# A change to a kernel

A Trainium2 kernel in raw Bass. Each change is traced through the code before it is run; then its result is given, and at the end why.

## The inputs

From the reference program:

~~~python
kernel_name = 'mk_recurrent_d1_jaxref_r2_1e5ea2'
~~~

The reference program's inputs, by name, type and shape:

~~~text
L0_attn_x: float32 [16, 1024, 512]
L0_attn_W_el: float32 [512, 24]
L0_attn_b_el: float32 [24]
L0_attn_W_le: float32 [24, 512]
L0_attn_b_le: float32 [512]
L0_ffn_router_w: float32 [8, 512]
L0_ffn_expert_weights: float32 [8, 512, 512]
~~~

## The kernel

This version passes the check below. Parts that the changes do not touch are left out, as marked.

~~~python
import math
from contextlib import ExitStack
import numpy as np
import concourse.bass as bass
from concourse import mybir
F32 = mybir.dt.float32
F16 = mybir.dt.float16
I32 = mybir.dt.int32
BF16 = mybir.dt.bfloat16
ALU = mybir.AluOpType
ACT = mybir.ActivationFunctionType
AXX = mybir.AxisListType.X
RMAX = bass.bass_isa.ReduceOp.max
P = 128
HALVES = 2
GOLAY_N, GOLAY_R = 24, 12
XS = 1024.0
CS = 16384.0
WS = 16384.0
EPS = 1e-5
INFO_W = 64
GT = 4
U = 4
FAR = 1 << 20
BLOCKS = (2, 4, 8, 16, 32)
def fourier_constants(E):
    H = E // 2
# ... lines 28 to 38 left out
    C = E // P
# ... lines 40 to 46 left out
def pair_path(NE):
    path = []
    for head in (0, *range(NE - 1, 1, -1)):
        path += [(head, b) for b in range(1, NE if head == 0 else head)]
    return path
def routing_constants(NE, cap, TB):
# ... lines 53 to 59 left out
    carry = np.tile(np.arange(TB) > 0, len(path))
# ... lines 61 to 65 left out
def build(nc, x_in, W_el, b_el, W_le, b_le, router_w, experts, consts, out):
    B, S, E = x_in.shape
    NE = experts.shape[0]
    N = B * S
    T = N // P
    C = E // P
    H = E // 2
    CH = H // P
    Q = H // 2
    TB = U * GT
    R = T // TB
    assert R == NE and Q == P
    NL = NE + GOLAY_N
    LH = 4
    NQ = NE * (NE - 1) // 2
    PATH = pair_path(NE)
    NX = NQ
    NT = NX + T
    assert NX % U == 0 and T % U == 0 and T == P
    XR = NX // U
    MR = NT // U
    TROWS = NQ * T + 2 * P
# ... lines 88 to 91 left out
    info_dram = nc.dram_tensor("token_info", (N, INFO_W), F32, kind="Internal").ap()
    info_tiles = info_dram.rearrange("(t p) w -> p t w", p=P)
    pair_tokens = nc.dram_tensor("pair_tokens", (TROWS, P), I32, kind="Internal").ap()
    pair_slots = pair_tokens.rearrange("r (c o) -> (r c) o", o=1)
    extra_dram = nc.dram_tensor("extra_sums", (NX, P, E), F32, kind="Internal").ap()
    ctx = ExitStack()
    with ctx:
        def sb(name, shape, dt=F32):
            return ctx.enter_context(nc.sbuf_tensor(name, shape, dt))
        def sem(name):
            return ctx.enter_context(nc.semaphore(name))
        w_hi = sb("w_hi", [P, NE, C, E], F16)
        w_lo = sb("w_lo", [P, NE, C, E], F16)
        arena = sb("arena", [P, 12288])
        xbuf = sb("xbuf", [P, U, GT, E])
        xT4 = sb("xT4", [P, 2, C, GT * P])
        CW = NE + 4 * NQ + NQ * TB + P + 2 + NQ + P
# ... lines 109 to 115 left out
        ident_b = sb("ident_b", [P, P], BF16)
        ident_h = sb("ident_h", [P, P], F16)
# ... lines 118 to 156 left out
        tile_tok = sb("tile_tok", [P, NT], I32)
        tile_exp = sb("tile_exp", [1, 3, P], I32)
        gidx = sb("gidx", [P, U], I32)
        sidx = sb("sidx", [P, U], I32)
# ... lines 161 to 163 left out
        inf2 = sb("inf2", [P, U, INFO_W])
        psum = ctx.enter_context(nc.psum_tensor("banks", [P, 8, 512], F32))
# ... lines 166 to 214 left out
        def two(t, i):
            return t[:, i:i + 2 * E].rearrange("p (s e) -> p s e", s=2)
        def two16(t, i):
            return t[:, i:i + E].bitcast(F16).rearrange("p (s e) -> p s e", s=2)
        x2 = xb[:, 0:U * E].rearrange("p (s e) -> p s e", s=U)
        raw2, uv2, o2, ysb2, s2, sg2 = (two(xb, U * E + 2 * E * i) for i in range(6))
        yp2 = raw2[:, :, H:E]
        t2, z2, g2 = (two(arena, 2 * E * i) for i in range(3))
        hi2, lo2 = (two16(arena, 6 * E + E * i) for i in range(2))
        hl2 = arena[:, 8 * E:10 * E].bitcast(F16).rearrange("p (s v c e) -> p s v c e", s=2, v=2, c=C)
        bT2 = arena[0:96, 10 * E:10 * E + P].bitcast(BF16).rearrange("p (s e) -> p s e", s=2)
        acc2 = two(arena, 11 * E)
        ebuf = arena[:, 13 * E:(13 + U) * E].rearrange("p (s e) -> p s e", s=U)
        v, at = {}, 0
        for name, m in (("st", 12), ("mv", 4), ("ve", 2), ("sd", 2), ("r0", 2), ("rt", 2), ("mu", 5), ("cnt", 5), ("ly", 5),
                        ("D", 1), ("wD", 1), ("a", 1), ("b", 1), ("arg", C), ("ph", C), ("s1", C), ("q1", C), ("q2", C)):
            v[name] = small[:, at:at + m]
            at += m
        v["st"] = v["st"].rearrange("p (r k) -> p r k", r=2)
        v["mv"] = v["mv"].rearrange("p (r k) -> p r k", r=2)
        def sems(names):
            return [sem(x) for x in names.split()]
        ld_x01, ld_cst, ld_small, ld_router = sems("ld_x01 ld_cst ld_small ld_router")
        ld_w = [sem(f"ld_w{i}") for i in range(LH)]
        ld_prep = sem("ld_prep")
        ld_x = [sem(f"ld_x{i}") for i in range(U)]
        dch, pch, d_ready, act_setup, filt_ready = sems("vector_chain pool_chain d_ready act_setup filt_ready")
# ... lines 242 to 254 left out
        pairs_ready, rank_mm, slot_ready, scattered, info_ready, info_stored = sems(
            "pairs_ready rank_mm slot_ready scattered info_ready info_stored")
        slot_seen, latT_seen, o_seen = sems("slot_seen latT_seen o_seen")
        prep_seen = sem("prep_seen")
        wdiff_ready, wadd_ready = sems("wdiff_ready wadd_ready")
        rows_ready, rows_loaded, rows_float, exps_mm, toks_mm, diag_ready, spread_mm, tiles_ready = sems(
            "rows_ready rows_loaded rows_float exps_mm toks_mm diag_ready spread_mm tiles_ready")
        ld_x2 = [sem(f"ld_x2_{i}") for i in range(U)]
        ld_e = [sem(f"ld_e{i}") for i in range(U)]
        stored = [sem(f"stored{i}") for i in range(2)]
        extra_stored = [sem(f"extra_stored{i}") for i in range(2)]
        inf_init, gidx_ready, sidx_ready, raw_ready, uv_ready, hi_ready, split_ready = sems(
            "inf_init gidx_ready sidx_ready raw_ready uv_ready hi_ready split_ready")
        coef_mul, coef_sum, coef_ready, x_done, x_scaled, acc_init, acc_ready = sems("coef_mul coef_sum coef_ready x_done x_scaled acc_init acc_ready")
        uvT_done, hl_ready, e_done, t_ready, z_ready, g_ready, y_done, y_copied, s_ready, sg_ready, o_ready = sems(
            "uvT_done hl_ready e_done t_ready z_ready g_ready y_done y_copied s_ready sg_ready o_ready")
        yp_ready = sem("yp_ready")
        TURN = (0, 1, 3, 5)
        block = ctx.enter_context(nc.Block())
        def after(eng, s, v):
            if isinstance(v, int) and v <= 0:
                return
            eng.wait_ge(s, v)
        def rounds(eng, count, step, head=1):
            for i in range(head):
                for k in range(U):
                    step(i, k)
            with eng.Fori(head, count - 1) as i:
                for k in range(U):
                    step(i, k)
            for k in range(U):
                step(count - 1, k, last=True)
        def main_rounds(eng, step):
            for k in range(U):
                step(XR, k)
            with eng.Fori(XR + 1, MR - 1) as i:
                for k in range(U):
                    step(i, k)
            for k in range(U):
                step(MR - 1, k, last=True)
        def first_main(i):
            return isinstance(i, int) and i == XR
        def at(i, k, ahead):
            return i + (k + ahead) // U, (k + ahead) % U
        def later_than_first(i):
            return not (isinstance(i, int) and i == 0)
        @block.sync
        def _(sp):
            sp.dma_start(x01, x_rows[0:2, :].rearrange("n e -> (n e)").partition_broadcast(P)).then_inc(ld_x01, 16)
            sp.dma_start(cst[:, :], consts).then_inc(ld_cst, 16)
            sp.dma_start(welraw, W_el.rearrange("(c p) n -> p c n", p=P)).then_inc(ld_small, 16)
            sp.dma_start(bel[:, :], b_el.partition_broadcast(P)).then_inc(ld_small, 16)
            sp.wait_ge(zeroed, 1)
            for g in range(3):
                sp.dma_start(wle[32 * g:32 * g + GOLAY_N, :], W_le).then_inc(ld_small, 16)
                sp.dma_start(wle[32 * g + GOLAY_N:32 * g + GOLAY_N + 1, :], b_le.rearrange("(a e) -> a e", a=1)).then_inc(ld_small, 16)
            sp.dma_start(rtr, router_w).then_inc(ld_router, 16)
            def load(i, k):
                after(sp, t1_done, GT * ((i - 1) * U + k + 1))
                after(sp, stats_ready, (i - 1) * U + k + 1)
                sp.dma_start(xbuf[:, k], x_tiles[:, bass.ds((i * U + k) * GT, GT), :]).then_inc(ld_x[k], 16)
            def load_for_norm(e):
                after(sp, norm_ready, e - LH + 1)
                sp.dma_start(raw[:, e % LH], experts[e].rearrange("(c p) o -> p c o", p=P)).then_inc(ld_w[e % LH], 16)
            def load_expert(e):
                after(sp, wpm_ready, e)
                sp.dma_start(prep, expert_rows[:, bass.ds(e, 1)].rearrange("p o c n -> p (o c) n")).then_inc(ld_prep, 16)
            load_for_norm(0)
            load_for_norm(1)
            load(0, 0)
            sp.wait_ge(far_ready, 1)
            sp.dma_start(pair_tokens.rearrange("(p r) c -> p (r c)", p=P), far).then_inc(far_stored, 16)
            load(0, 1)
            for e in range(2, NE):
                load_for_norm(e)
                if e < U:
                    load(0, e)
            load_expert(0)
            for k in range(U):
                load(1, k)
            load_expert(1)
            with sp.Fori(2, R) as i:
                for k in range(U):
                    load(i, k)
                load_expert(i)
            for n in range(NX):
                sp.wait_ge(acc_ready, n + 1)
                sp.dma_start(extra_dram[n], acc2[:, n % 2]).then_inc(extra_stored[n % 2], 16)
            sp.wait_ge(tiles_ready, 3)
            for b in range(2):
                sp.wait_ge(extra_stored[b], 16 * (NX // 2))
            def extra_sum(i, k, last=False):
                m = (i - XR) * U + k
                if not first_main(i):
                    sp.wait_ge(t_ready, m - U + 1)
                which = sp.value_load(tile_exp[0:1, 2, bass.ds(m, 1)], min_val=0, max_val=NX - 1)
                sp.dma_start(ebuf[:, k], extra_dram[bass.ds(which, 1)].rearrange("o p e -> p (o e)")).then_inc(ld_e[k], 16)
            main_rounds(sp, extra_sum)
        @block.gpsimd
        def _(pool):
            G = nc.gpsimd
            n = [0]
            def link(ins):
                n[0] += 1
                ins.then_inc(pch, 1)
                pool.wait_ge(pch, n[0])
# ... lines 361 to 368 left out
            G.tensor_copy(ident_b[:, :], ident[:, :])
            G.tensor_copy(ident_h[:, :], ident[:, :]).then_inc(ident_ready, 1)
            G.memset(far, FAR).then_inc(far_ready, 1)
            G.iota(tok[:, 1, :], pattern=[[P, TB]], base=-P * TB, channel_multiplier=1).then_inc(iota_ready, 1)
# ... lines 373 to 389 left out
            def scatter(i, buf=0):
                pool.wait_ge(slot_ready, i + 1)
                pool.sem_inc(slot_seen, 1)
                for t in range(TB):
                    pool.indirect_dma_start(
                        out=pair_slots, out_offset=bass.IndirectOffsetOnAxis(ap=slot[:, buf, t:t + 1], axis=0),
                        in_=tok[:, buf, t:t + 1], in_offset=None).then_inc(scattered, 16)
# ... lines 397 to 406 left out
            for h in range(2):
                pool.indirect_dma_start(out=tokT[:, h], out_offset=None, in_=pair_tokens,
                                        in_offset=bass.IndirectOffsetOnAxis(ap=trow[:, h:h + 1], axis=1)).then_inc(rows_loaded, 16)
            pool.wait_ge(info_stored, 16 * R)
            def gather(k):
                tokens = bass.IndirectOffsetOnAxis(ap=gidx[:, k:k + 1], axis=0)
                pool.indirect_dma_start(out=x2[:, k], out_offset=None, in_=x_rows, in_offset=tokens,
                                        bounds_check=N - 1, oob_is_err=False).then_inc(ld_x2[k], 16)
                pool.indirect_dma_start(out=inf2[:, k], out_offset=None, in_=info_dram, in_offset=tokens,
                                        bounds_check=N - 1, oob_is_err=False).then_inc(ld_x2[k], 16)
            def scatter_out(k):
                pool.indirect_dma_start(out=out_rows, out_offset=bass.IndirectOffsetOnAxis(ap=sidx[:, k:k + 1], axis=0),
                                        in_=o2[:, k % 2], in_offset=None,
                                        bounds_check=N - 1, oob_is_err=False).then_inc(stored[k % 2], 16)
            def extra_coef(n):
                k = n % U
                pool.wait_ge(ld_x2[k], 32 * (n // U + 1))
                after(pool, x_scaled, n - U + 1)
                c = 8 + PATH[n][1]
                G.tensor_tensor(cab[:, k, 0:1], inf2[:, k, c:c + 1], tq[:, 7, n:n + 1], ALU.mult).then_inc(coef_ready, 1)
            def main_coef(i, k):
                m = (i - XR) * U + k
                pool.wait_ge(ld_x2[k], 32 * (i + 1))
                if not (first_main(i) and k < 2):
                    pool.wait_ge(coef_sum, m - 1)
                G.tensor_tensor(ctmp[:, k % 2], onehot[:, bass.ds(m, 1)].rearrange("p o s e -> p (o s) e"),
                                inf2[:, k, 8:8 + NE].unsqueeze(1).broadcast_to([P, 2, NE]), ALU.mult).then_inc(coef_mul, 1)
            def extra_step(n):
                if n + 2 < NX:
                    extra_coef(n + 2)
                else:
                    main_coef(*at(n // U, n % U, 2))
                pool.wait_ge(gidx_ready, n + U + 1)
                pool.wait_ge(uvT_done, n + 1)
                gather(n % U)
            def step(i, k, last=False):
                m, j, b = (i - XR) * U + k, i * U + k, k % 2
                if not (last and k + 2 >= U):
                    main_coef(*at(i, k, 2))
                pool.wait_ge(sg_ready, m + 1)
                if not (first_main(i) and k < 2):
                    pool.wait_ge(stored[b], 16 * ((i - XR) * (U // 2) + k // 2))
                G.tensor_tensor(o2[:, b], sg2[:, b], x2[:, k], ALU.add).then_inc(o_ready, 1)
                pool.wait_ge(sidx_ready, m + 1)
                if not last:
                    pool.wait_ge(gidx_ready, j + U + 1)
                pool.wait_ge(o_ready, m + 1)
                pool.sem_inc(o_seen, 1)
                if not last:
                    gather(k)
                scatter_out(k)
# ... lines 458 to 466 left out
            for b in range(2):
                pool.wait_ge(stored[b], 16 * (T // 2))
        @block.scalar
        def _(act):
            def norm(e):
                act.wait_ge(ld_w[e % LH], 16 * (e // LH + 1))
                nc.scalar.activation(w_lo[:, e].bitcast(BF16), raw[:, e % LH], ACT.Square,
                                     accum_out=norm2[:, e:e + 1]).then_inc(norm_ready, 1)
# ... lines 475 to 495 left out
            nc.scalar.activation(wcat[:, :, 0:NE], psum[:, 3, 0:C * NE].rearrange("p (c n) -> p c n", c=C),
                                 ACT.Copy).then_inc(m_copied, 1)
            norm(2)
            norm(3)
            def high(e, scale, buf=0):
                parts = w_hi[:, bass.ds(e, 1)].rearrange("p o c n -> p (o c) n")
                nc.scalar.activation(parts[:, 0:CH], quart[:, buf], ACT.Copy, scale=scale[:, 1:2])
                nc.scalar.activation(parts[:, CH:C], diff[:, bass.ds(e, 1)].rearrange("p o c n -> p (o c) n"), ACT.Copy,
                                     scale=scale[:, 0:1]).then_inc(whi_ready, 1)
            def turn_copy(i, k, q):
                t = (i * U + k) * GT + q
                act.wait_ge(t1_done, t + 1)
                if q == 0:
                    after(act, mm1_done, i * U + k - 1)
                nc.scalar.activation(xT4[:, k % 2, :, q * P:(q + 1) * P], psum[:, TURN[q]].rearrange("p (c n) -> p c n", c=C),
                                     ACT.Copy).then_inc(t1_copied, 1)
            def latT_copy(i, k):
                g = i * U + k
                act.wait_ge(mm1_done, g + 1)
                after(act, back_done, g - 1)
                nc.scalar.activation(latT[:, k % 2], psum[:, 2], ACT.Copy).then_inc(latT_copied, 1)
            def exps(n):
                act.wait_ge(dx_ready, n + 1)
                nc.scalar.activation(ex, dl, ACT.Exp)
                nc.scalar.activation(e2, d2, ACT.Exp).then_inc(exp_ready, 1)
            def bits_copy(n):
                act.wait_ge(corr_ready, n + 1)
                after(act, info_stored, 16 * n)
                for c in range(3):
                    last = nc.scalar.activation(info_bits[:, :, c, 0:GOLAY_N], bits.rearrange("p n t -> p t n"), ACT.Copy)
                last.then_inc(bits_copied, 1)
            def info_store(n):
                act.wait_ge(info_ready, n + 1)
                act.wait_ge(bits_copied, n + 1)
                act.dma_start(info_tiles[:, bass.ds(n * TB, TB), :], info[:, :, :]).then_inc(info_stored, 16)
            def step1(i, k, last=False):
                ahead = not (last and k + 1 >= U)
                later = later_than_first(i)
# ... lines 534 to 557 left out
                if later and k == 3:
                    if second:
                        high(0, wscale[:, 0])
                        high(1, wscale[:, 1], 1)
                    else:
                        high(i, wsc[:, 0])
            act.wait_ge(far_stored, 16)
            act.wait_ge(info_init, 1)
            for q in range(GT):
                turn_copy(0, 0, q)
            rounds(act, R, step1, head=2)
            info_store(R - 2)
            exps(R - 1)
            bits_copy(R - 1)
            info_store(R - 1)
            def front(i, k):
                n, b = i * U + k, k % 2
                act.wait_ge(uvT_done, n + 1)
                if isinstance(i, int) and n < NX + 2:
                    after(act, x_done, n - 1)
                else:
                    act.wait_ge(y_done, (i - XR) * U + k - 1)
                nc.scalar.activation(hl2[:, b], psum[:, 0].bitcast(F16).rearrange("p (v c n) -> p v c n", v=2, c=C), ACT.Copy)
                nc.scalar.activation(bT2[:, b], psum[0:96, 1, 0:P // 2].bitcast(BF16), ACT.Copy).then_inc(hl_ready, 1)
            def high_part(i, k):
                n, b = i * U + k, k % 2
                act.wait_ge(uv_ready, n + 1)
                after(act, uvT_done, n - 1)
                nc.scalar.activation(hi2[:, b], uv2[:, b], ACT.Copy, scale=inf2[:, k, 1:2]).then_inc(hi_ready, 1)
            def extra_step(n):
                k, b = n % U, n % 2
                act.wait_ge(x_done, n + 1)
                act.wait_ge(coef_ready, n + 1)
                after(act, acc_ready, n - 1)
                nc.scalar.activation(t2[:, b], psum[:, 4 + k], ACT.Copy, scale=cab[:, k, 0:1]).then_inc(x_scaled, 1)
                front(*at(n // U, k, 1))
                high_part(*at(n // U, k, 2))
            def step(i, k, last=False):
                m, b = (i - XR) * U + k, k % 2
                if not (last and k + 1 >= U):
                    front(*at(i, k, 1))
                if not (last and k + 2 >= U):
                    high_part(*at(i, k, 2))
                act.wait_ge(z_ready, m + 1)
                if not (first_main(i) and k < 2):
                    act.wait_ge(sg_ready, m - 1)
                nc.scalar.activation(g2[:, b], z2[:, b], ACT.Silu, bias=inf2[:, k, 2:3]).then_inc(g_ready, 1)
                act.wait_ge(y_done, m + 1)
                if not (first_main(i) and k < 2):
                    act.wait_ge(s_ready, m - 1)
                nc.scalar.activation(ysb2[:, b, Q:E], psum[:, 2 + b, Q:E], ACT.Copy, scale=1.0 / (XS * CS)).then_inc(y_copied, 1)
            high_part(0, 0)
            high_part(0, 1)
            front(0, 0)
            for n in range(NX):
                extra_step(n)
            main_rounds(act, step)
        @block.vector
        def _(dve):
            n = [0]
            def link(ins):
                n[0] += 1
                ins.then_inc(dch, 1)
                dve.wait_ge(dch, n[0])
            def chain(s, base):
                c = [0]
                def link_in(ins, beside=None):
                    c[0] += 1
                    ins.then_inc(s, 1)
                    if beside:
                        beside()
                    dve.wait_ge(s, base + c[0])
                return link_in
            V = nc.vector
# ... lines 632 to 718 left out
            def scales():
                dve.wait_ge(norm_root, 1)
                link(V.tensor_scalar(norm_all[:, :], norm_all[:, :], 1e-18, None, ALU.max))
                link(V.reciprocal(wscale[:, :, 0], norm_all[:, :]))
                V.tensor_scalar(unscale[:, :], norm_all[:, :], 0.5 / (XS * WS), None, ALU.mult)
                V.tensor_scalar(wscale[:, :, 1], wscale[:, :, 0], WS / 2, None, ALU.mult)
                link(V.tensor_scalar(wscale[:, :, 0], wscale[:, :, 0], WS, None, ALU.mult))
                dve.sem_inc(wsc_ready, 1)
            def scale_of(e):
                V.tensor_copy(wsc[:, :, :], wscale[:, bass.ds(e, 1), :]).then_inc(wsc_ready, 1)
            def low_sums(e, scale, buf=0):
                lo, hi = (t[:, bass.ds(e, 1), 0:CH].rearrange("p o c n -> p (o c) n") for t in (w_lo, w_hi))
                dve.wait_ge(whi_ready, e + 1)
                V.scalar_tensor_tensor(lo, quart[:, buf], scale[:, 1:2], hi, ALU.mult, ALU.subtract).then_inc(wsum_ready, 1)
            def low_differences(e):
                V.scalar_tensor_tensor(w_lo[:, e, CH:C], diff[:, e], wscale[:, e, 0:1], w_hi[:, e, CH:C], ALU.mult,
                                       ALU.subtract).then_inc(wlo_ready, 1)
            def stat(i, k, q):
                if q == 0:
                    dve.wait_ge(ld_x[k], 16 * (i + 1))
                ins = V.bn_stats(st6[:, k * GT + q], xbuf[:, k, q])
                if q == GT - 1:
                    ins.then_inc(stats_ready, 1)
            def deviations(i):
                dve.wait_ge(stats_ready, U * (i + 1))
                V.tensor_copy(rt1[:, 3], st6[:, :, 0])
                for t in range(TB):
                    last = V.bn_aggr(mv1[:, t], st6[:, t])
                last.then_inc(aggr_ready, 1)
                dve.wait_ge(aggr_ready, i + 1)
                V.tensor_scalar(rt1[:, 0], mv1[:, :, 1], EPS, None, ALU.add).then_inc(var_ready, 1)
            NONE = [None] * (U - 1) * GT
            def newton_steps(i):
                ve, sd, r0, rt = (rt1[:, c] for c in range(4))
                def first():
                    dve.wait_ge(sd_ready, i + 1)
                    V.reciprocal(r0, sd).then_inc(newton, 1)
                def square():
                    dve.wait_ge(newton, 4 * i + 1)
                    V.tensor_tensor(rt, r0, r0, ALU.mult).then_inc(newton, 1)
                def product():
                    dve.wait_ge(newton, 4 * i + 2)
                    V.tensor_tensor(rt, rt, ve, ALU.mult).then_inc(newton, 1)
                def factor():
                    dve.wait_ge(newton, 4 * i + 3)
                    V.tensor_scalar(rt, rt, -0.5, 1.5, ALU.mult, ALU.add).then_inc(newton, 1)
                def final():
                    dve.wait_ge(newton, 4 * i + 4)
                    V.tensor_scalar(mean4[:, :], mv1[:, :, 0], 4.0, None, ALU.mult)
                    V.tensor_tensor(rstd[:, :], r0, rt, ALU.mult).then_inc(rstd_ready, 1)
                return [first, square, product, factor, final]
            def over(a):
                return a.rearrange("p n t -> p t n")
            def each(a, m):
                return a.unsqueeze(1).broadcast_to([P, m, TB])
            def along(a, m):
                return a.unsqueeze(2).broadcast_to([P, m, TB])
            def tiles_of(i, k):
                return [lambda q=q: stat(i, k, q) for q in range(GT)]
# ... lines 778 to 829 left out
            def place(n, buf=0, beside=NONE):
# ... lines 831 to 845 left out
                V.tensor_copy(slot[:, buf, :], slotf).then_inc(slot_ready, 1)
            def step1(i, k, last=False):
                later = later_than_first(i)
                if later and k == 0:
# ... lines 850 to 932 left out
            dve.wait_ge(exps_mm, 1)
            V.tensor_copy(tile_exp[:, :, :], psum[0:1, 1, 0:3 * P].rearrange("o (v t) -> o v t", v=3)).then_inc(tiles_ready, 1)
            dve.wait_ge(spread_mm, 1)
            V.tensor_tensor(onehot, psum[:, 3, 0:2 * P].rearrange("p (s t) -> p t s", s=2).unsqueeze(3).broadcast_to([P, T, 2, NE]),
# ... lines 937 to 943 left out
            dve.wait_ge(toks_mm, 1)
            V.tensor_copy(tile_tok[:, :], psum[:, 5, 0:NT]).then_inc(tiles_ready, 1)
            def gidx_copy(i, k):
                V.tensor_copy(gidx[:, k:k + 1], tile_tok[:, bass.ds(i * U + k, 1)]).then_inc(gidx_ready, 1)
            def halves_of(i, k):
                n, b = i * U + k, k % 2
                dve.wait_ge(ld_x2[k], 32 * (i + 1))
                after(dve, hi_ready, n - 1)
                V.tensor_tensor(raw2[:, b, 0:H], x2[:, k, 0:H], x2[:, k, H:E], ALU.add).then_inc(raw_ready, 1)
                V.tensor_tensor(uv2[:, b, H:E], x2[:, k, 0:H], x2[:, k, H:E], ALU.subtract)
                dve.wait_ge(raw_ready, n + 1)
                V.scalar_tensor_tensor(uv2[:, b, 0:Q], raw2[:, b, 0:Q], inf2[:, k, 0:1], raw2[:, b, Q:H], ALU.subtract, ALU.add)
                V.tensor_tensor(uv2[:, b, Q:H], raw2[:, b, 0:Q], raw2[:, b, Q:H], ALU.subtract).then_inc(uv_ready, 1)
            def low_part(i, k):
                n, b = i * U + k, k % 2
                dve.wait_ge(hi_ready, n + 1)
                after(dve, uvT_done, n - 1)
                V.scalar_tensor_tensor(lo2[:, b], uv2[:, b], inf2[:, k, 1:2], hi2[:, b], ALU.mult,
                                       ALU.subtract).then_inc(split_ready, 1)
            def main_coef(i, k):
                m = (i - XR) * U + k
                dve.wait_ge(coef_mul, m + 1)
                if first_main(i):
                    dve.wait_ge(x_scaled, NX - U + k + 1)
                V.tensor_reduce(cab[:, k], ctmp[:, k % 2], AXX, ALU.add).then_inc(coef_sum, 1)
            def extra_step(n):
                b = n % 2
                halves_of(*at(n // U, n % U, 2))
                dve.wait_ge(x_scaled, n + 1)
                after(dve, extra_stored[b], 16 * (n // 2))
                dve.wait_ge(acc_init, 1)
                after(dve, acc_ready, n)
                V.scalar_tensor_tensor(acc2[:, b], acc2[:, 1 - b], again[:, n:n + 1], t2[:, b], ALU.mult,
                                       ALU.add).then_inc(acc_ready, 1)
                gidx_copy(n // U + 1, n % U)
                low_part(*at(n // U, n % U, 2))
                if n + 2 >= NX:
                    main_coef(*at(n // U, n % U, 2))
            def step(i, k, last=False):
                m, b = (i - XR) * U + k, k % 2
                dve.wait_ge(ld_e[k], 16 * (i - XR + 1))
                dve.wait_ge(coef_sum, m + 1)
                dve.wait_ge(e_done, 2 * m + 1)
                V.scalar_tensor_tensor(t2[:, b], psum[:, 4 + b], cab[:, k, 0:1], ebuf[:, k], ALU.mult,
                                       ALU.add).then_inc(t_ready, 1)
                ahead = not (last and k + 2 >= U)
                if ahead:
                    halves_of(*at(i, k, 2))
                if not last:
                    gidx_copy(i + 1, k)
                dve.wait_ge(e_done, 2 * m + 2)
                if not (first_main(i) and k < 2):
                    dve.wait_ge(g_ready, m - 1)
                dve.wait_ge(t_ready, m + 1)
                V.scalar_tensor_tensor(z2[:, b], psum[:, 6 + b], cab[:, k, 1:2], t2[:, b], ALU.mult,
                                       ALU.add).then_inc(z_ready, 1)
                if ahead:
                    low_part(*at(i, k, 2))
                    main_coef(*at(i, k, 2))
                if not first_main(i):
                    dve.wait_ge(stored[b], 16 * ((i - XR - 1) * (U // 2) + k // 2 + 1))
                dve.wait_ge(y_copied, m + 1)
                for part, sign in enumerate((ALU.add, ALU.subtract)):
                    ins = V.scalar_tensor_tensor(yp2[:, b, part * Q:(part + 1) * Q], psum[:, 2 + b, 0:Q], 1.0 / (XS * CS),
                                                 ysb2[:, b, Q:H], ALU.mult, sign)
                ins.then_inc(yp_ready, 1)
                dve.wait_ge(yp_ready, m + 1)
                for part, sign in enumerate((ALU.add, ALU.subtract)):
                    ins = V.tensor_tensor(s2[:, b, part * H:(part + 1) * H], yp2[:, b, 0:H], ysb2[:, b, H:E], sign)
                ins.then_inc(s_ready, 1)
                V.tensor_copy(sidx[:, k:k + 1], tile_tok[:, bass.ds(i * U + k, 1)]).then_inc(sidx_ready, 1)
                if not (first_main(i) and k < 2):
                    dve.wait_ge(o_ready, m - 1)
                dve.wait_ge(g_ready, m + 1)
                dve.wait_ge(s_ready, m + 1)
                V.tensor_tensor(sg2[:, b], s2[:, b], g2[:, b], ALU.mult).then_inc(sg_ready, 1)
            dve.wait_ge(tiles_ready, 3)
            for k in range(U):
                gidx_copy(0, k)
            halves_of(0, 0)
            low_part(0, 0)
            halves_of(0, 1)
            low_part(0, 1)
            for n in range(NX):
                extra_step(n)
            main_rounds(dve, step)
        @block.tensor
        def _(pe):
            mm = nc.tensor.matmul
            pe.wait_ge(ident_ready, 2)
            pe.wait_ge(ld_router, 16)
# ... lines 1035 to 1060 left out
            def turn(i, k, q):
                t = (i * U + k) * GT + q
                if q == 0:
                    pe.wait_ge(ld_x[k], 16 * (i + 1))
                after(pe, t1_copied, t - GT + 1)
                for c in range(C):
                    last = nc.tensor.transpose(psum[:, TURN[q], c * P:(c + 1) * P], xbuf[:, k, q, c * P:(c + 1) * P], ident[:, :])
                last.then_inc(t1_done, 1)
            def logits(i, k):
                g = i * U + k
                pe.wait_ge(t1_copied, GT * (g + 1))
                after(pe, latT_copied, g)
                for c in range(C):
                    last = mm(psum[:, 2], wcat[:, c], xT4[:, k % 2, c], start=(c == 0), stop=(c == C - 1))
                last.then_inc(mm1_done, 1)
            def turn_back(i, k):
                pe.wait_ge(latT_copied, i * U + k + 1)
                after(pe, lat_copied, i)
                pe.sem_inc(latT_seen, 1)
                for q in range(GT):
                    t = k * GT + q
                    last = nc.tensor.transpose(psum[:, 4, t * NL:(t + 1) * NL], latT[0:NL, k % 2, q * P:(q + 1) * P],
                                               ident[0:NL, 0:NL])
                last.then_inc(back_done, 1)
            def rank(n):
                pe.wait_ge(pairs_ready, n + 1)
                onehot = pairs.rearrange("p q t -> p (q t)")
                mm(psum[:, 6, 0:NQ * TB], nbefore[:, :], onehot, start=True, stop=True)
                mm(psum[:, 7, 0:NQ * TB], ones[:, :], onehot, start=True, stop=True).then_inc(rank_mm, 1)
            def step1(i, k, last=False):
                ahead = not (last and k + 1 >= U)
                nxt = at(i, k, 1)
# ... lines 1093 to 1108 left out
            pe.wait_ge(t1_copied, T)
            for v_, col in enumerate((tsel[:, 0, 2:3], tsel[:, 0, 3:4], tslot[:, 0:1])):
                last = mm(psum[0:1, 1, v_ * P:(v_ + 1) * P], col, ident[:, :], start=True, stop=True)
            last.then_inc(exps_mm, 1)
            mm(psum[:, 3, 0:2 * P], ones[:, :], tdiag[:, :, :].rearrange("p s t -> p (s t)"), start=True,
               stop=True).then_inc(spread_mm, 1)
            pe.wait_ge(rows_float, 1)
            for h in range(2):
                last = mm(psum[:, 5, 0:NT], tokTf[:, h], to_tile[:, h], start=(h == 0), stop=(h == 1))
            last.then_inc(toks_mm, 1)
            pe.wait_ge(tiles_ready, 3)
            pe.wait_ge(wsum_ready, NE)
            pe.wait_ge(wlo_ready, NE)
            def front(i, k):
                n, b = i * U + k, k % 2
                pe.wait_ge(split_ready, n + 1)
                after(pe, hl_ready, n)
                nc.tensor.transpose(psum[0:96, 1, 0:P // 2].bitcast(BF16), inf2[:, k, 16:64].bitcast(BF16), ident_b[:, :])
                turned = psum[:, 0].bitcast(F16).rearrange("p (v c n) -> p v c n", v=2, c=C)
                for v_, part in enumerate((hi2, lo2)):
                    for c in range(C):
                        last = nc.tensor.transpose(turned[:, v_, c], part[:, b, c * P:(c + 1) * P], ident_h[:, :])
                last.then_inc(uvT_done, 1)
            def expert(ps, b, e):
                hi, lo = hl2[:, b, 0], hl2[:, b, 1]
                for c in range(C):
                    wh = w_hi[:, bass.ds(e, 1), c].rearrange("p o n -> p (o n)")
                    wl = w_lo[:, bass.ds(e, 1), c].rearrange("p o n -> p (o n)")
                    mm(ps, hi[:, c], wh, start=(c == 0), stop=False)
                    mm(ps, hi[:, c], wl, start=False, stop=False)
                    end = mm(ps, lo[:, c], wh, start=False, stop=(c == C - 1))
                return end
            def extra_step(n):
                k, b = n % U, n % 2
                after(pe, x_scaled, n - U + 1)
                pe.wait_ge(hl_ready, n + 1)
                expert(psum[:, 4 + k], b, PATH[n][1]).then_inc(x_done, 1)
                front(*at(n // U, k, 1))
            def step(i, k, last=False):
                m, b = (i - XR) * U + k, k % 2
                which = [pe.value_load(tile_exp[0:1, c, bass.ds(m, 1)], min_val=0, max_val=NE - 1) for c in range(2)]
                hi, lo = hl2[:, b, 0], hl2[:, b, 1]
                if first_main(i) and k < 2:
                    pe.wait_ge(x_scaled, NX - U + k + 1)
                else:
                    pe.wait_ge(t_ready, m - 1)
                pe.wait_ge(hl_ready, i * U + k + 1)
                expert(psum[:, 4 + b], b, which[0]).then_inc(e_done, 1)
                if not (last and k + 1 >= U):
                    front(*at(i, k, 1))
                if first_main(i) and k < 2:
                    pe.wait_ge(x_scaled, NX - U + k + 3)
                else:
                    pe.wait_ge(z_ready, m - 1)
                expert(psum[:, 6 + b], b, which[1]).then_inc(e_done, 1)
                if not (first_main(i) and k < 2):
                    pe.wait_ge(s_ready, m - 1)
                yb = psum[:, 2 + b]
                mm(yb, bT2[:, b], wle3[:, :], start=True, stop=False)
                for c in range(C):
                    if c < 2:
                        ys, fh, fl = yb[:, c * Q:(c + 1) * Q], cq_hi[:, c], cq_lo[:, c]
                    else:
                        ys, fh, fl = yb[:, H:E], c_hi[:, c - 2], c_lo[:, c - 2]
                    mm(ys, hi[:, c], fh, start=False, stop=False)
                    mm(ys, hi[:, c], fl, start=False, stop=False)
                    end = mm(ys, lo[:, c], fh, start=False, stop=(c == C - 1))
                end.then_inc(y_done, 1)
            front(0, 0)
            for n in range(NX):
                extra_step(n)
            main_rounds(pe, step)
_INS = ["L0_attn_x", "L0_attn_W_el", "L0_attn_b_el", "L0_attn_W_le", "L0_attn_b_le", "L0_ffn_router_w",
        "L0_ffn_expert_weights"]
def kernel(**inputs):
    import concourse.bacc as bacc
    from concourse.bass_utils import run_bass_kernel_spmd as run
    nc = bacc.Bacc("TRN2", target_bir_lowering=False, num_devices=1)
    arrays, args = {}, []
    for name in _INS:
        a = np.ascontiguousarray(inputs[name])
        arrays[f"in_{name}"] = a
        args.append(nc.dram_tensor(f"in_{name}", a.shape, mybir.dt.from_np(a.dtype), kind="ExternalInput").ap())
# ... lines 1192 to 1196 left out
    args.append(nc.dram_tensor("in_consts", table.shape, F32, kind="ExternalInput").ap())
    args.append(nc.dram_tensor("out_0", shape, F32, kind="ExternalOutput").ap())
# ... lines 1199 to 1202 left out
~~~

## The check

Each version is built for the chip and then run in the instruction-level simulator with its race detector on. The run must end, and the outputs must be finite and agree with the reference within bounds. A version can fail by a data race, a semaphore race, a deadlock, NaN or inf, wrong values, a read of memory that it has not written, or a refusal by the build. The simulator fills memory that was never written with NaN and refuses most reads of bytes that still belong to an earlier tile.

## Change 1, to the kernel above

~~~diff
--- before.py
+++ after.py
@@ -220,9 +220,13 @@
         raw2, uv2, o2, ysb2, s2, sg2 = (two(xb, U * E + 2 * E * i) for i in range(6))
         yp2 = raw2[:, :, H:E]
         t2, z2, g2 = (two(arena, 2 * E * i) for i in range(3))
-        hi2, lo2 = (two16(arena, 6 * E + E * i) for i in range(2))
-        hl2 = arena[:, 8 * E:10 * E].bitcast(F16).rearrange("p (s v c e) -> p s v c e", s=2, v=2, c=C)
-        bT2 = arena[0:96, 10 * E:10 * E + P].bitcast(BF16).rearrange("p (s e) -> p s e", s=2)
+        NB = 2 * C + 1
+        parts2 = arena[:, 6 * E:6 * E + NB * P].bitcast(F16).rearrange("p (s m) -> p s m", s=2)
+        hi2, lo2 = parts2[:, :, 0:E], parts2[:, :, E:2 * E]
+        bits2 = parts2[:, :, 2 * E:2 * E + 96].bitcast(BF16)
+        turned2 = arena[:, 6 * E + NB * P:6 * E + 2 * NB * P].bitcast(F16).rearrange("p (s m n) -> p s m n", s=2, m=NB)
+        hl2 = turned2[:, :, 0:2 * C].rearrange("p s (v c) n -> p s v c n", v=2)
+        bT2 = turned2[0:96, :, 2 * C].bitcast(BF16)
         acc2 = two(arena, 11 * E)
         ebuf = arena[:, 13 * E:(13 + U) * E].rearrange("p (s e) -> p s e", s=U)
         v, at = {}, 0
@@ -266,8 +270,10 @@
         inf_init, gidx_ready, sidx_ready, raw_ready, uv_ready, hi_ready, split_ready = sems(
             "inf_init gidx_ready sidx_ready raw_ready uv_ready hi_ready split_ready")
         coef_mul, coef_sum, coef_ready, x_done, x_scaled, acc_init, acc_ready = sems("coef_mul coef_sum coef_ready x_done x_scaled acc_init acc_ready")
-        uvT_done, hl_ready, e_done, t_ready, z_ready, g_ready, y_done, y_copied, s_ready, sg_ready, o_ready = sems(
-            "uvT_done hl_ready e_done t_ready z_ready g_ready y_done y_copied s_ready sg_ready o_ready")
+        turned = [sem(f"turned{i}") for i in range(2)]
+        split_seen, bits_seen, y_seen, sum_seen = sems("split_seen bits_seen y_seen sum_seen")
+        bits_in, pad_ready, e_done, t_ready, z_ready, g_ready, y_done, y_copied, s_ready, sg_ready, o_ready = sems(
+            "bits_in pad_ready e_done t_ready z_ready g_ready y_done y_copied s_ready sg_ready o_ready")
         yp_ready = sem("yp_ready")
         TURN = (0, 1, 3, 5)
         block = ctx.enter_context(nc.Block())
@@ -294,6 +300,10 @@
                 step(MR - 1, k, last=True)
         def first_main(i):
             return isinstance(i, int) and i == XR
+        def turns_before(i, k):
+            return 16 * (i * (U // 2) + k // 2)
+        def later_than(i, k):
+            return not (isinstance(i, int) and i * U + k < 2)
         def at(i, k, ahead):
             return i + (k + ahead) // U, (k + ahead) % U
         def later_than_first(i):
@@ -337,19 +347,49 @@
                 for k in range(U):
                     load(i, k)
                 load_expert(i)
+            def turn_extra(n):
+                b = n % 2
+                sp.wait_ge(split_ready, n + 1)
+                after(sp, x_done, n - 1)
+                sp.dma_start_transpose(turned2[:, b, 0:2 * C], parts2[:, b, 0:2 * E]).then_inc(turned[b], 16)
+            def turn_main(i, k):
+                m, b = (i - XR) * U + k, k % 2
+                sp.wait_ge(split_ready, i * U + k + 1)
+                sp.sem_inc(split_seen, 1)
+                sp.wait_ge(bits_in, m + 1)
+                sp.sem_inc(bits_seen, 1)
+                if first_main(i) and k < 2:
+                    sp.wait_ge(x_done, NX + k - 1)
+                else:
+                    sp.wait_ge(y_done, m - 1)
+                sp.sem_inc(y_seen, 1)
+                sp.dma_start_transpose(turned2[:, b], parts2[:, b]).then_inc(turned[b], 16)
+            def extra_sum(i, k):
+                m = (i - XR) * U + k
+                if not first_main(i):
+                    sp.wait_ge(t_ready, m - U + 1)
+                    sp.sem_inc(sum_seen, 1)
+                which = sp.value_load(tile_exp[0:1, 2, bass.ds(m, 1)], min_val=0, max_val=NX - 1)
+                sp.dma_start(ebuf[:, k], extra_dram[bass.ds(which, 1)].rearrange("o p e -> p (o e)")).then_inc(ld_e[k], 16)
+            def step(i, k, last=False):
+                if not (last and k + 2 >= U):
+                    turn_main(*at(i, k, 2))
+                    extra_sum(*at(i, k, 2))
+            turn_extra(0)
+            turn_extra(1)
             for n in range(NX):
+                if n + 2 < NX:
+                    turn_extra(n + 2)
+                else:
+                    turn_main(*at(n // U, n % U, 2))
                 sp.wait_ge(acc_ready, n + 1)
                 sp.dma_start(extra_dram[n], acc2[:, n % 2]).then_inc(extra_stored[n % 2], 16)
             sp.wait_ge(tiles_ready, 3)
             for b in range(2):
                 sp.wait_ge(extra_stored[b], 16 * (NX // 2))
-            def extra_sum(i, k, last=False):
-                m = (i - XR) * U + k
-                if not first_main(i):
-                    sp.wait_ge(t_ready, m - U + 1)
-                which = sp.value_load(tile_exp[0:1, 2, bass.ds(m, 1)], min_val=0, max_val=NX - 1)
-                sp.dma_start(ebuf[:, k], extra_dram[bass.ds(which, 1)].rearrange("o p e -> p (o e)")).then_inc(ld_e[k], 16)
-            main_rounds(sp, extra_sum)
+            extra_sum(XR, 0)
+            extra_sum(XR, 1)
+            main_rounds(sp, step)
         @block.gpsimd
         def _(pool):
             G = nc.gpsimd
@@ -437,16 +477,16 @@
                 else:
                     main_coef(*at(n // U, n % U, 2))
                 pool.wait_ge(gidx_ready, n + U + 1)
-                pool.wait_ge(uvT_done, n + 1)
+                pool.wait_ge(split_ready, n + 1)
                 gather(n % U)
             def step(i, k, last=False):
                 m, j, b = (i - XR) * U + k, i * U + k, k % 2
-                if not (last and k + 2 >= U):
-                    main_coef(*at(i, k, 2))
                 pool.wait_ge(sg_ready, m + 1)
                 if not (first_main(i) and k < 2):
                     pool.wait_ge(stored[b], 16 * ((i - XR) * (U // 2) + k // 2))
                 G.tensor_tensor(o2[:, b], sg2[:, b], x2[:, k], ALU.add).then_inc(o_ready, 1)
+                if not (last and k + 2 >= U):
+                    main_coef(*at(i, k, 2))
                 pool.wait_ge(sidx_ready, m + 1)
                 if not last:
                     pool.wait_ge(gidx_ready, j + U + 1)
@@ -570,34 +610,31 @@
             exps(R - 1)
             bits_copy(R - 1)
             info_store(R - 1)
-            def front(i, k):
-                n, b = i * U + k, k % 2
-                act.wait_ge(uvT_done, n + 1)
-                if isinstance(i, int) and n < NX + 2:
-                    after(act, x_done, n - 1)
-                else:
-                    act.wait_ge(y_done, (i - XR) * U + k - 1)
-                nc.scalar.activation(hl2[:, b], psum[:, 0].bitcast(F16).rearrange("p (v c n) -> p v c n", v=2, c=C), ACT.Copy)
-                nc.scalar.activation(bT2[:, b], psum[0:96, 1, 0:P // 2].bitcast(BF16), ACT.Copy).then_inc(hl_ready, 1)
+            def bits_part(i, k):
+                b = k % 2
+                act.wait_ge(ld_x2[k], 32 * (i + 1))
+                act.wait_ge(turned[b], turns_before(i, k))
+                nc.scalar.activation(bits2[:, b], inf2[:, k, 16:64].bitcast(BF16), ACT.Copy).then_inc(bits_in, 1)
             def high_part(i, k):
                 n, b = i * U + k, k % 2
                 act.wait_ge(uv_ready, n + 1)
-                after(act, uvT_done, n - 1)
+                if later_than(i, k):
+                    act.wait_ge(turned[b], turns_before(i, k))
                 nc.scalar.activation(hi2[:, b], uv2[:, b], ACT.Copy, scale=inf2[:, k, 1:2]).then_inc(hi_ready, 1)
             def extra_step(n):
                 k, b = n % U, n % 2
+                high_part(*at(n // U, k, 2))
+                if n + 2 >= NX:
+                    bits_part(*at(n // U, k, 2))
                 act.wait_ge(x_done, n + 1)
                 act.wait_ge(coef_ready, n + 1)
                 after(act, acc_ready, n - 1)
                 nc.scalar.activation(t2[:, b], psum[:, 4 + k], ACT.Copy, scale=cab[:, k, 0:1]).then_inc(x_scaled, 1)
-                front(*at(n // U, k, 1))
-                high_part(*at(n // U, k, 2))
             def step(i, k, last=False):
                 m, b = (i - XR) * U + k, k % 2
-                if not (last and k + 1 >= U):
-                    front(*at(i, k, 1))
                 if not (last and k + 2 >= U):
                     high_part(*at(i, k, 2))
+                    bits_part(*at(i, k, 2))
                 act.wait_ge(z_ready, m + 1)
                 if not (first_main(i) and k < 2):
                     act.wait_ge(sg_ready, m - 1)
@@ -606,9 +643,9 @@
                 if not (first_main(i) and k < 2):
                     act.wait_ge(s_ready, m - 1)
                 nc.scalar.activation(ysb2[:, b, Q:E], psum[:, 2 + b, Q:E], ACT.Copy, scale=1.0 / (XS * CS)).then_inc(y_copied, 1)
+            act.wait_ge(pad_ready, 1)
             high_part(0, 0)
             high_part(0, 1)
-            front(0, 0)
             for n in range(NX):
                 extra_step(n)
             main_rounds(act, step)
@@ -957,7 +994,8 @@
             def low_part(i, k):
                 n, b = i * U + k, k % 2
                 dve.wait_ge(hi_ready, n + 1)
-                after(dve, uvT_done, n - 1)
+                if later_than(i, k):
+                    dve.wait_ge(turned[b], turns_before(i, k))
                 V.scalar_tensor_tensor(lo2[:, b], uv2[:, b], inf2[:, k, 1:2], hi2[:, b], ALU.mult,
                                        ALU.subtract).then_inc(split_ready, 1)
             def main_coef(i, k):
@@ -969,16 +1007,16 @@
             def extra_step(n):
                 b = n % 2
                 halves_of(*at(n // U, n % U, 2))
+                gidx_copy(n // U + 1, n % U)
+                low_part(*at(n // U, n % U, 2))
                 dve.wait_ge(x_scaled, n + 1)
                 after(dve, extra_stored[b], 16 * (n // 2))
                 dve.wait_ge(acc_init, 1)
                 after(dve, acc_ready, n)
                 V.scalar_tensor_tensor(acc2[:, b], acc2[:, 1 - b], again[:, n:n + 1], t2[:, b], ALU.mult,
                                        ALU.add).then_inc(acc_ready, 1)
-                gidx_copy(n // U + 1, n % U)
-                low_part(*at(n // U, n % U, 2))
-                if n + 2 >= NX:
-                    main_coef(*at(n // U, n % U, 2))
+                if n + 1 >= NX:
+                    main_coef(*at(n // U, n % U, 1))
             def step(i, k, last=False):
                 m, b = (i - XR) * U + k, k % 2
                 dve.wait_ge(ld_e[k], 16 * (i - XR + 1))
@@ -989,8 +1027,6 @@
                 ahead = not (last and k + 2 >= U)
                 if ahead:
                     halves_of(*at(i, k, 2))
-                if not last:
-                    gidx_copy(i + 1, k)
                 dve.wait_ge(e_done, 2 * m + 2)
                 if not (first_main(i) and k < 2):
                     dve.wait_ge(g_ready, m - 1)
@@ -999,9 +1035,8 @@
                                        ALU.add).then_inc(z_ready, 1)
                 if ahead:
                     low_part(*at(i, k, 2))
-                    main_coef(*at(i, k, 2))
-                if not first_main(i):
-                    dve.wait_ge(stored[b], 16 * ((i - XR - 1) * (U // 2) + k // 2 + 1))
+                if not (last and k + 1 >= U):
+                    main_coef(*at(i, k, 1))
                 dve.wait_ge(y_copied, m + 1)
                 for part, sign in enumerate((ALU.add, ALU.subtract)):
                     ins = V.scalar_tensor_tensor(yp2[:, b, part * Q:(part + 1) * Q], psum[:, 2 + b, 0:Q], 1.0 / (XS * CS),
@@ -1011,13 +1046,18 @@
                 for part, sign in enumerate((ALU.add, ALU.subtract)):
                     ins = V.tensor_tensor(s2[:, b, part * H:(part + 1) * H], yp2[:, b, 0:H], ysb2[:, b, H:E], sign)
                 ins.then_inc(s_ready, 1)
-                V.tensor_copy(sidx[:, k:k + 1], tile_tok[:, bass.ds(i * U + k, 1)]).then_inc(sidx_ready, 1)
                 if not (first_main(i) and k < 2):
                     dve.wait_ge(o_ready, m - 1)
                 dve.wait_ge(g_ready, m + 1)
                 dve.wait_ge(s_ready, m + 1)
                 V.tensor_tensor(sg2[:, b], s2[:, b], g2[:, b], ALU.mult).then_inc(sg_ready, 1)
+                if not first_main(i):
+                    dve.wait_ge(stored[b], 16 * ((i - XR - 1) * (U // 2) + k // 2 + 1))
+                V.tensor_copy(sidx[:, k:k + 1], tile_tok[:, bass.ds(i * U + k, 1)]).then_inc(sidx_ready, 1)
+                if not last:
+                    gidx_copy(i + 1, k)
             dve.wait_ge(tiles_ready, 3)
+            V.memset(parts2[:, :, 2 * E + 96:2 * E + P], 0.0).then_inc(pad_ready, 1)
             for k in range(U):
                 gidx_copy(0, k)
             halves_of(0, 0)
@@ -1119,16 +1159,6 @@
             pe.wait_ge(tiles_ready, 3)
             pe.wait_ge(wsum_ready, NE)
             pe.wait_ge(wlo_ready, NE)
-            def front(i, k):
-                n, b = i * U + k, k % 2
-                pe.wait_ge(split_ready, n + 1)
-                after(pe, hl_ready, n)
-                nc.tensor.transpose(psum[0:96, 1, 0:P // 2].bitcast(BF16), inf2[:, k, 16:64].bitcast(BF16), ident_b[:, :])
-                turned = psum[:, 0].bitcast(F16).rearrange("p (v c n) -> p v c n", v=2, c=C)
-                for v_, part in enumerate((hi2, lo2)):
-                    for c in range(C):
-                        last = nc.tensor.transpose(turned[:, v_, c], part[:, b, c * P:(c + 1) * P], ident_h[:, :])
-                last.then_inc(uvT_done, 1)
             def expert(ps, b, e):
                 hi, lo = hl2[:, b, 0], hl2[:, b, 1]
                 for c in range(C):
@@ -1141,9 +1171,8 @@
             def extra_step(n):
                 k, b = n % U, n % 2
                 after(pe, x_scaled, n - U + 1)
-                pe.wait_ge(hl_ready, n + 1)
+                pe.wait_ge(turned[b], turns_before(n // U, k) + 16)
                 expert(psum[:, 4 + k], b, PATH[n][1]).then_inc(x_done, 1)
-                front(*at(n // U, k, 1))
             def step(i, k, last=False):
                 m, b = (i - XR) * U + k, k % 2
                 which = [pe.value_load(tile_exp[0:1, c, bass.ds(m, 1)], min_val=0, max_val=NE - 1) for c in range(2)]
@@ -1152,10 +1181,8 @@
                     pe.wait_ge(x_scaled, NX - U + k + 1)
                 else:
                     pe.wait_ge(t_ready, m - 1)
-                pe.wait_ge(hl_ready, i * U + k + 1)
+                pe.wait_ge(turned[b], turns_before(i, k) + 16)
                 expert(psum[:, 4 + b], b, which[0]).then_inc(e_done, 1)
-                if not (last and k + 1 >= U):
-                    front(*at(i, k, 1))
                 if first_main(i) and k < 2:
                     pe.wait_ge(x_scaled, NX - U + k + 3)
                 else:
@@ -1174,7 +1201,6 @@
                     mm(ys, hi[:, c], fl, start=False, stop=False)
                     end = mm(ys, lo[:, c], fh, start=False, stop=(c == C - 1))
                 end.then_inc(y_done, 1)
-            front(0, 0)
             for n in range(NX):
                 extra_step(n)
             main_rounds(pe, step)
~~~

### Trace

1. Hunks in diff order.
 - Arena views: `hi2`, `lo2`, `bits2` become slices of `parts2`; `hl2`, `bT2` become slices of `turned2`.
 - Semaphores: `uvT_done` and `hl_ready` go; `turned[0..1]`, `bits_in`, `pad_ready` and four `_seen` names come.
 - Helpers `turns_before`, `later_than`.
 - Sync: `turn_extra`, `turn_main` (DMA transposes); `extra_sum` runs two tiles ahead.
 - Pool: the extra gather waits on `split_ready`; the main `main_coef` moves after the `o2` add.
 - Scalar: `front` removed, `bits_part` added, `high_part` moved earlier.
 - Vector: `low_part`, `gidx_copy`, `main_coef`, `sidx` copy and the `stored` wait move; a pad memset is added.
 - PE: `front` removed; `turned[b]` waits added; PSUM banks 0 and 1 are no longer used there.

2. Sizes. `Q == P` gives E=512, H=256, C=4. T=128 and TB=16 give R=NE=8, NQ=NX=28, XR=7, NT=156, MR=39. NB=9. `parts2` covers arena columns 3072..4224, 2304 halves, 1152 per slot: hi 0..512, lo 512..1024, bits 1024..1120, pad 1120..1152. `turned2` covers 4224..5376, also 2 x 9 x 128 halves. `acc2` starts at 5632, so nothing overlaps. No memory is added.

3. Is the transpose legal? It is issued from Sync, has a 2-byte dtype, 128 partitions and an SBUF destination; offsets inside the arena (4608 B, slot pitch 2304 B) are multiples of 32. These meet the Trainium skill's DMA page under its transpose constraints. Block c of the output must be block c of the input transposed, and [P,8,128] from [P,1024] has that shape. The builder's treatment of the 3-D output is not shown. The pool gathers do not transpose and no other queue does, so the page's warning about two transposing streams does not apply.

4. Who writes each transposed byte? hi by Scalar (`hi_ready`), then lo by Vector, which waited `hi_ready` before `split_ready`; Sync waits `split_ready`. Bits come by `bits_in`. The extra turn reads only 0:2E. Pad: memset, `pad_ready`, Scalar, `hi_ready`, `split_ready`. All four are covered before the first main turn. The bf16-to-bf16 Copy of the bits preserves their finite values.

5. Could the pad memset hit live arena data? It waits `tiles_ready` 3. The setup views of the arena are left out, so its earlier readers cannot be listed in full; no printed line shows a conflict.

6. Turn counts. `turns_before(i,k)` = 16*(2i+k//2) = 16*(n//2). n=0: PE waits 16. n=2: Scalar and Vector wait 16 before rewriting slot 0, PE waits 32. n=28: the rewrite waits 224, which is turns 0,2..26, 14 of them. n=155: PE waits 16*77+16=1248, 78 turns on slot 1. Can two turns on one semaphore mix their partial counts? Turn n+2 needs `x_done` n+1, and PE reached that only after waiting for turn n. They cannot.

7. `turned2` reuse. Extra turn n waits `x_done` n-1, so expert n-2 has read the slot. Main m=0 waits 27, m=1 waits 28, m=2 waits `y_done` 1. Each names the last reader of that slot.

8. Deadlock in the extra part? Vector step n: `halves_of(n+2)` needs `hi_ready` n+1, then `low_part(n+2)` needs turn n. Turn n was issued in Sync iteration n-2 ahead of that store, and needs `x_done` n-1. PE expert n-2 needs `x_scaled` n-5. Scalar raises `uv`-dependent `hi_ready` n+3 before waiting on `x_done` n+1. Every edge points backwards. At n=26 Sync needs `split_ready` 29 and `bits_in` 1; both precede Scalar's wait for `x_done` 27, so no cycle forms.

9. Main part, tile m. Sync step m waits `split_ready` for m+2, `bits_in` m+3 and `y_done` m+1. Vector and Scalar supply the first two within step m, and the only turn they need for that is turn m. `ld_e` for m+2 follows; Vector needs it in step m+2. At m=125 the last three steps also close: `last` with k>=2 skips the work ahead.

10. Coefficients. Vector sums m=0 at n=27 and m+1 in step m. Pool multiplies m=0,1 at n=26,27 and m+2 in step m after `o2`. Pool waits `coef_sum` m+1, raised in Vector step m-1. Vector waits `coef_mul` m+2, raised in Pool step m-1 after `sg_ready` m. No cycle. `cab` slot k's extra reader is covered by `x_scaled` 25+k.

11. Index copies. `gidx_ready` is 4 initially, n+5 after extra n, 33+m after main m; Pool waits exactly those. `sidx` slot k is rewritten after `stored[b]` for tile m-4: m=4 waits 16, m=6 waits 32. Pool issues `sidx` users only after `sg_ready`, which Vector raises before that copy, so the order matches.

12. Gather overwrite of `x2[:, k]` and `inf2[:, k]`. In the main part `sg_ready` m+1 implies `g_ready` m+1, after `bits_part` m on the Scalar FIFO; `o_ready` covers Pool's own reads. In the extra part `split_ready` n+1 covers halves, hi and lo.

13. What about Pool's own `extra_coef(n)` read of `inf2[:, k]`? Formerly `gidx_copy` stood after `x_scaled` n+1, so `gidx_ready` n+5 implied `coef_ready` n+1. Now it stands before that wait, and implies only `coef_ready` n. At n=0, `gather(0)` may follow with no semaphore for coefficient 0. What remains is Pool program order: the read is issued two steps before the gather on the same queue. The Trainium skill's GPSIMD page warns that consecutive Pool instructions are no barrier between Q7 cores. In the extra loop, `extra_coef` calls for later tiles and several waits lie between. This is a possible race on paper; whether the detector accepts issue order for an earlier read and a later DMA from that queue is not shown.

14. PSUM: extra n=24 used bank 4, covered by `x_scaled` 25; banks 6,7 by 27 and 28. `psum[:, 2+b]` waits `s_ready` m-1. Removing `front` removes only banks 0 and 1 traffic.

15. Weighing. Counts, slot reuse and progress all close. The riskiest new access is the transpose into `turned2`, closed by `x_done`/`y_done` ahead of it and `turned[b]` after it. The open points are the Pool read in step 13 and the builder's handling of the 3-D transpose. The forecast is that it passes, with a data race on `inf2` as the leading alternative.

Verdict before the run: it passes the check (chance of passing: 66 in 100).

### Result

The version failed with a data race.

~~~text
RaceCondition: Single-core race (core 0)
WRITE(inf2) without proper synchronization with prior op READ(inf2) which is Pool instruction #191, but this WRITE is only synchronized with Pool instructions through #148. The current op is SDMA packets on SWDGE queue 0 (qPoolDynamic) engines 0,1,2,3,4,5,6,7,8,9,10,11,12,13,14,15 (#139 on engine 0).
Prior Instruction I-913 :  PL TensorTensor wait:S[ld_x2_0]>=32 out=[dt.float32@cab_set:[[8, 128], [1, 1]]] in=[dt.float32@inf2_set+9:[[256, 128], [1, 1]], dt.float32@tq_set+196:[[252, 128], [1, 1]]] op=AluOpType.mult  update:S[coef_ready]++1
Current Instruction I-925 :  PL DMACopy out=[dt.float32@inf2_set:[[256, 128], [1, 64]]] in=[dt.float32@token_info_set:[[64, 16384], [1, 64]], dt.int32@gidx_set:[[4, 128], [1, 1]], R[Pool_val_16383_923]] queue=qPoolDynamic mode=Copy oob_is_err=False cce_op=AluOpType.bypass single_packet=False ant_dge_precooked=False  update:S[ld_x2_0]+=16
~~~

## Trying a fix

Step 13 found this fault. I-913 is `extra_coef(0)`, reading `inf2_set+9`; I-925 is the second DMA of `gather(0)`. The gather's waits reach Pool #148, short of #191. Pool must wait for `coef_ready` n+1 before each extra gather.

~~~diff
--- before.py
+++ after.py
@@ -479,4 +479,5 @@
                 pool.wait_ge(gidx_ready, n + U + 1)
                 pool.wait_ge(split_ready, n + 1)
+                pool.wait_ge(coef_ready, n + 1)
                 gather(n % U)
             def step(i, k, last=False):
~~~

`extra_coef(n)` raises count n+1 two steps earlier, so the wait orders its read before the gather and cannot deadlock. Later increments follow the counted ones on Pool. Main gathers are covered: `sg_ready` m+1 rests on `coef_sum` m+1, hence `coef_mul` m+1. The message stops at tile 0, so a later fault in the transposes or the looped waits may still show; the counts traced there close. Chance of passing: 77 in 100.

The patched version passed the check.

The pass confirms that the added wait supplies the missing order and that nothing else in the change trips the check; the patched version was not run on a chip. It cures the fault and takes back no line of the change. Pool only stops before each extra gather until that coefficient is done. "Two steps earlier" holds from n=2; coefficients 0 and 1 are likely issued in left-out lines. No other printed place needs mending.

## Why change 1 failed

The deciding rule, from the message, is that Pool issue order does not order a Pool compute read before a later SWDGE write of the same bytes. The GPSIMD skill page agrees in part: completion does not hold back the next Pool instruction, and cores drift apart. Before the change, `gidx_copy` stood after Vector's wait for `x_scaled`, so `gidx_ready` carried the read's completion.

On a chip a lagging core could in principle read the new row. Whether that happens across the intervening waits and the DMA latency is not run and not settled.

The trace in hindsight. Step 13 named the exact pair, with the correct counts, then left it open on "What remains is Pool program order" and "several waits lie between". Those waits were not tested for what they carry: `extra_coef(n+2)` waits for `x_scaled` n-1, and `split_ready` n+1 carries no more than `coef_ready` n-2, through the earlier waits of Vector and Scalar. In two printed places Pool does not rely on its own issue order: `link` waits on `pch`, and the main `step` waits for `o_ready` m+1 before `gather(k)`. Together with the cited GPSIMD page, that called for a forecast of a data race. Step 15 then ranked an established missing edge below a pass.

Step 3 gave 4608 B as an offset inside the arena. That is the size of each region: `parts2` starts at byte 12288 and `turned2` at byte 16896. Both are multiples of 32, so its alignment conclusion stands. The 3-D transpose left open in steps 3 and 15 was accepted by the build and remains in the patched version, which passed.

To carry over. When a copy that raises a semaphore moves above another wait, recompute what that semaphore implied for every waiter. A Pool compute read followed by a Pool-issued DMA write of the same bytes needs a wait that covers the read's completion, directly or through a chain, or an explicit drain.
